# A change to a kernel

A Trainium2 kernel in Tile for eight cores. Each change is traced through the code before it is run; then its result is given, and at the end why.

## The reference

~~~python
import numpy as np
import jax
import jax.numpy as jnp
def _softmax(x, axis=-1):
    return jax.nn.softmax(x, axis=axis)
def _gelu(x):
    return jax.nn.gelu(x, approximate=True)
def _silu(x):
    return jax.nn.silu(x)
def _sigmoid(x):
    return jax.nn.sigmoid(x)
def _layernorm(x, axis=-1, eps=1e-05):
    m = jnp.mean(x, axis=axis, keepdims=True)
    v = jnp.var(x, axis=axis, keepdims=True)
    return (x - m) / jnp.sqrt(v + eps)
def _scatter_add(tgt, idx, src, axis=0):
    return tgt.at[idx].add(src)
def _segment_sum(src, seg, n):
    return jax.ops.segment_sum(src, seg, n)
kernel_name = 'mk_seq_postln_d1_jaxref_r8_eb6085'
def setup_float32(seed: int=0):
    np.random.seed(seed)
    _w = jnp.asarray
    def _L0_attn_setup():
        import jax, jax.numpy as jnp
        import numpy as np
        MAX_DIST = 8
        GUIDANCE_WEIGHT = 0.4
        EPS_MAG = 1e-06
        EPS_COS = 1e-08
        EPS_WSUM = 1e-08
        key = jax.random.key(0)
        k1, k2 = jax.random.split(key)
        embeddings = jax.random.normal(k1, (4, 256, 128), dtype=jnp.float32)
        guidance_trajectories = jax.random.normal(k2, (64, 128), dtype=jnp.float32)
        return {'embeddings': embeddings, 'guidance_trajectories': guidance_trajectories}
    _L0_attn_in = _L0_attn_setup()
    def _L0_ffn_setup():
        import jax, jax.numpy as jnp
        import numpy as np
        B, S, D, F, E = (4, 256, 128, 512, 8)
        LN_EPS = 1e-05
        key = jax.random.key(0)
        ks = jax.random.split(key, 6)
        sc = 0.02
        return {'x': jax.random.normal(ks[0], (B, S, D), dtype=jnp.float32), 'Wr': jax.random.normal(ks[1], (D, E), dtype=jnp.float32) * sc, 'br': jnp.zeros((E,), jnp.float32), 'ln_g': jnp.ones((D,), jnp.float32), 'ln_b': jnp.zeros((D,), jnp.float32), 'W1': jax.random.normal(ks[2], (E, D, F), dtype=jnp.float32) * sc, 'b1': jnp.zeros((E, F), jnp.float32), 'W2': jax.random.normal(ks[3], (E, F, D), dtype=jnp.float32) * sc, 'b2': jnp.zeros((E, D), jnp.float32)}
    _L0_ffn_in = _L0_ffn_setup()
    _d = {'L0_attn_embeddings': _L0_attn_in['embeddings'], 'L0_attn_guidance_trajectories': _L0_attn_in['guidance_trajectories'], 'L0_ffn_Wr': _L0_ffn_in['Wr'], 'L0_ffn_br': _L0_ffn_in['br'], 'L0_ffn_ln_g': _L0_ffn_in['ln_g'], 'L0_ffn_ln_b': _L0_ffn_in['ln_b'], 'L0_ffn_W1': _L0_ffn_in['W1'], 'L0_ffn_b1': _L0_ffn_in['b1'], 'L0_ffn_W2': _L0_ffn_in['W2'], 'L0_ffn_b2': _L0_ffn_in['b2']}
    _x0 = _d['L0_attn_embeddings']
    _d['L0_attn_embeddings'] = jax.random.normal(jax.random.fold_in(jax.random.key(0), 1), (16, 256, 128), dtype=_x0.dtype)
    del _x0
    return _d
def reference_float32(L0_attn_embeddings, L0_attn_guidance_trajectories, L0_ffn_Wr, L0_ffn_br, L0_ffn_ln_g, L0_ffn_ln_b, L0_ffn_W1, L0_ffn_b1, L0_ffn_W2, L0_ffn_b2):
    def _L0_attn_ref(embeddings, guidance_trajectories):
        import jax, jax.numpy as jnp
        import numpy as np
        MAX_DIST = 8
        GUIDANCE_WEIGHT = 0.4
        EPS_MAG = 1e-06
        EPS_COS = 1e-08
        EPS_WSUM = 1e-08
        B, S, D = embeddings.shape
        W = min(MAX_DIST, S - 1)
        diffs = embeddings[:, 1:, :] - embeddings[:, :-1, :]
        pos = jnp.arange(S)[:, None]
        k = jnp.arange(W)[None, :]
        idx = pos - W + k
        valid = (idx >= 0) & (pos >= 1)
        windows = diffs[:, jnp.clip(idx, 0, S - 2), :]
        w = jnp.minimum(pos, W)
        j = k - (W - w)
        lin = jnp.where(w > 1, 0.1 + 0.9 * j / jnp.maximum(w - 1, 1), 0.1)
        pos_weights = jnp.where(valid, lin, 0.0).astype(embeddings.dtype)
        mag = jnp.linalg.norm(windows, axis=-1, keepdims=True)
        is_valid_mag = mag > EPS_MAG
        normed = jnp.where(is_valid_mag, windows / jnp.where(is_valid_mag, mag, 1.0), 0.0)
        mag_weights = jnp.tanh(mag * 2.0)
        combined = pos_weights[None, :, :, None] * mag_weights
        g_norm = jnp.linalg.norm(guidance_trajectories, axis=-1)
        a_norm = jnp.linalg.norm(normed, axis=-1)
        dots = jnp.einsum('bswd,gd->bswg', normed, guidance_trajectories)
        sims = dots / (jnp.maximum(a_norm, EPS_COS)[..., None] * jnp.maximum(g_norm, EPS_COS))
        g_weights = jax.nn.softmax(sims * 2.0, axis=-1)
        influence = jnp.einsum('bswg,gd->bswd', g_weights, guidance_trajectories)
        blended = (1.0 - GUIDANCE_WEIGHT) * normed + GUIDANCE_WEIGHT * influence
        weight_sum = jnp.maximum(combined.sum(axis=2), EPS_WSUM)
        trajectories = (blended * combined).sum(axis=2) / weight_sum
        return trajectories
    def _L0_ffn_ref(x, Wr, br, ln_g, ln_b, W1, b1, W2, b2):
        import jax, jax.numpy as jnp
        import numpy as np
        B, S, D, F, E = (4, 256, 128, 512, 8)
        LN_EPS = 1e-05
        tokens_shape = x.shape[:-1]
        xt = x.reshape(-1, x.shape[-1])
        router_logits = xt @ Wr + br
        router_probs = jax.nn.softmax(router_logits, axis=-1)
        gates = jnp.max(router_probs, axis=-1, keepdims=True)
        idx = jnp.argmax(router_probs, axis=-1)
        onehot = jax.nn.one_hot(idx, E, dtype=xt.dtype)
        mu = jnp.mean(xt, axis=-1, keepdims=True)
        var = jnp.mean(jnp.square(xt - mu), axis=-1, keepdims=True)
        xn = (xt - mu) * jax.lax.rsqrt(var + LN_EPS) * ln_g + ln_b
        h = jnp.einsum('te,td,edf->tf', onehot, xn, W1) + b1[idx]
        h = jax.nn.relu(h)
        y = jnp.einsum('te,tf,efd->td', onehot, h, W2) + b2[idx]
        y = y * gates
        return y.reshape(tokens_shape + (y.shape[-1],))
    x = L0_attn_embeddings
    x = _layernorm(x + _L0_attn_ref(x, L0_attn_guidance_trajectories), axis=-1)
    x = _layernorm(x + _L0_ffn_ref(x, L0_ffn_Wr, L0_ffn_br, L0_ffn_ln_g, L0_ffn_ln_b, L0_ffn_W1, L0_ffn_b1, L0_ffn_W2, L0_ffn_b2), axis=-1)
    return x
_drawn_inputs = setup_float32
def setup_float32(seed=0):
    import zlib
    import numpy as np
    out = dict(_drawn_inputs(seed))
    spreads = {'L0_ffn_br': (0.0, 0.376),
     'L0_ffn_ln_g': (1.0, 0.6),
     'L0_ffn_ln_b': (0.0, 0.8),
     'L0_ffn_b1': (0.0, 0.8),
     'L0_ffn_b2': (0.0, 0.463)}
    factors = {'L0_ffn_Wr': 2.717, 'L0_ffn_W1': 4.831, 'L0_ffn_W2': 3.854}
    for name, (base, spread) in spreads.items():
        noise = np.random.default_rng([zlib.crc32(name.encode()), seed]).standard_normal(out[name].shape)
        drawn = base * np.exp(spread * noise) if base else spread * noise
        out[name] = jnp.asarray(drawn.astype(out[name].dtype))
    for name, factor in factors.items():
        out[name] = (out[name] * factor).astype(out[name].dtype)
    return out
def setup_inputs():
    return {k: jnp.asarray(v).astype(jnp.bfloat16) for k, v in setup_float32(0).items()}
def reference(**inputs):
    out = reference_float32(**{k: v.astype(jnp.float32) for k, v in inputs.items()})
    return jax.tree.map(lambda v: v.astype(jnp.bfloat16), out)
~~~

## The kernel

This version passes the check below.

~~~python
import numpy as np
import ml_dtypes
from concourse import mybir
import concourse.bass as bass
from concourse.libnrt import logical_to_physical_core_id, PhysicalAddress, get_dma_mask_from_physical
F32 = mybir.dt.float32
BF = mybir.dt.bfloat16
U32 = mybir.dt.uint32
ACT = mybir.ActivationFunctionType
ALU = mybir.AluOpType
AX = mybir.AxisListType
def input_shard_spec():
    ax = ("core_a", "core_b", "hbm")
    return {"L0_attn_embeddings": (ax, None, None), "L0_ffn_W1": (ax, None, None), "L0_ffn_b1": (ax, None)}
def _consts():
    bf = ml_dtypes.bfloat16
    at = np.zeros((256, 256), np.float32)
    rs = np.ones(256, np.float32)
    for s in range(1, 256):
        w = min(s, 8)
        rs[s] = 10.0 * (w - 1) if w > 1 else 10.0
        for k in range(w):
            at[s - w + k, s] = (w - 1) + 9 * k if w > 1 else 1.0
    a = at.reshape(128, 2, 128, 2).transpose(0, 1, 3, 2).reshape(128, 512).astype(bf)
    cf = (1e-8 * rs.reshape(128, 2)).astype(np.float32)
    cf = np.concatenate([cf, np.arange(128, dtype=np.float32)[:, None], np.zeros((128, 1), np.float32)], 1)
    return a, cf
ORDER = ((0, 3, 4, 5, 2, 1, 6, 7), (0, 3, 4, 1, 5, 2, 6, 7))
UNITS = (
    ((0, 0, "A"), (0, 1, "A"), (3, 0, "A"), (3, 1, "A"), (4, 0, "A"), (4, 1, "A"), (5, 0, "A"), (5, 1, "A"),
     (1, 0, "A"), (1, 1, "A"), (2, 0, "D"), (2, 1, "A"), (6, 0, "A"), (6, 1, "D"), (7, 0, "A"), (7, 1, "A")),
    ((0, 0, "E"), (3, 0, "A"), (0, 1, "E"), (3, 1, "A"), (4, 0, "A"), (4, 1, "A"), (1, 0, "D"), (1, 1, "A"),
     (5, 0, "A"), (5, 1, "D"), (2, 0, "A"), (2, 1, "D"), (6, 0, "A"), (6, 1, "A"), (7, 0, "D"), (7, 1, "A")),
)
HOW = (
    {0: "V", 3: "V", 4: "V", 5: "Q", 1: "V", 2: "Q", 6: "P", 7: "P"},
    {0: "E", 3: "V", 4: "Q", 1: "V", 5: "P", 2: "V", 6: "P", 7: "P"},
)
AHEAD = 3
def kernel(tc, ins, outs):
    nc = tc.nc
    x, g = ins["L0_attn_embeddings"], ins["L0_attn_guidance_trajectories"]
    out = outs[0]
    V, S, T, P = nc.vector, nc.scalar, nc.tensor, nc.gpsimd
    at_np, cf_np = _consts()
    at_d = nc.inline_tensor(at_np, name="at")
    cf_d = nc.inline_tensor(cf_np, name="cf")
    E = mybir.EngineType
    with (
        tc.sbuf_pool(name="k", bufs=1) as k,
        tc.sbuf_pool(name="w", bufs=2) as w,
        tc.sbuf_pool(name="hsp", bufs=6) as hsp,
        tc.sbuf_pool(name="xmp", bufs=16) as xmp,
        tc.psum_pool(name="pa", bufs=6) as pa,
        tc.psum_pool(name="py", bufs=1) as py,
    ):
        gsb = k.tile([64, 128], BF, name="gsb")
        nc.sync.dma_start(out=gsb[:], in_=g[:, :])
        xt = k.tile([128, 2, 2, 128], BF, name="xt")
        nc.sync.dma_start(out=xt[:], in_=x.rearrange("b (p j) d -> p b j d", j=2))
        warm = k.tile([128, 2], F32, name="warm")
        wr = k.tile([128, 8], BF, name="wr")
        nc.sync.dma_start(out=wr[:], in_=ins["L0_ffn_Wr"][:, :])
        lg = k.tile([128, 2], BF, name="lg")
        nc.sync.dma_start(out=lg[:, 0:1], in_=ins["L0_ffn_ln_g"].rearrange("(p o) -> p o", o=1))
        nc.sync.dma_start(out=lg[:, 1:2], in_=ins["L0_ffn_ln_b"].rearrange("(p o) -> p o", o=1))
        w1 = k.tile([128, 512], BF, name="w1")
        nc.sync.dma_start(out=w1[:], in_=ins["L0_ffn_W1"].rearrange("o d f -> d (o f)"))
        b1 = k.tile([1, 512], BF, name="b1")
        nc.sync.dma_start(out=b1[:], in_=ins["L0_ffn_b1"][:, :])
        atb = k.tile([128, 512], BF, name="atb")
        nc.sync.dma_start(out=atb[:], in_=at_d[:])
        cf = k.tile([128, 4], F32, name="cf_sb")
        nc.sync.dma_start(out=cf[:], in_=cf_d[:])
        brb = k.tile([128, 8], BF, name="brb")
        nc.sync.dma_start(out=brb[:], in_=ins["L0_ffn_br"].rearrange("(o e) -> o e", o=1).broadcast_to([128, 8]))
        b2 = k.tile([8, 128], BF, name="b2")
        nc.sync.dma_start(out=b2[:], in_=ins["L0_ffn_b2"][:, :])
        w2 = k.tile([128, 8, 4, 128], BF, name="w2")
        for q in range(2):
            nc.sync.dma_start(out=w2[:, 4 * q:4 * q + 4], in_=ins["L0_ffn_W2"][4 * q:4 * q + 4].rearrange("e (p c) d -> p e c d", c=4))
        at = atb[:].rearrange("p (a j q) -> p a j q", a=2, j=2)
        epsr, iotap = cf[:, 0:2], cf[:, 2:3]
        ones = k.tile([128, 128], BF, name="ones")
        ident_t = k.tile([128, 128], BF, name="ident")
        shift_t = k.tile([128, 128], BF, name="shift")
        nident_t = k.tile([128, 128], BF, name="nident")
        ident, shift, nident = ident_t[:], shift_t[:], nident_t[:]
        mh = k.tile([128, 8], F32, name="mh")
        xTs = k.tile([128, 2, 2, 132], BF, name="xTs")
        xn = k.tile([128, 2, 2, 128], BF, name="xn")
        every = k.tile([128, 2, 8, 256], BF, name="every")
        junk = k.tile([128, 1024], F32, name="junk")
        gss = k.tile([64, 2], F32, name="gss")
        gn = k.tile([64, 128], BF, name="gn")
        gw = k.tile([128, 2, 72], BF, name="gw")
        gT = k.tile([128, 64], BF, name="gT")
        g4 = k.tile([64, 137], BF, name="g4")
        cw = k.tile([128, 8], F32, name="cw")
        xws = k.tile([128, 2, 2, 8], F32, name="xws")
        brf = k.tile([128, 8], F32, name="brf")
        mm = k.tile([128, 128], BF, name="mm")
        lgf = k.tile([128, 2], F32, name="lgf")
        wp = k.tile([128, 8, 512], BF, name="wp")
        wmine = k.tile([128, 512], BF, name="wmine")
        nrow = k.tile([1, 128], BF, name="nrow")
        yb = [py.tile([128, 2, 128], F32, name=f"yb{h}") for h in range(2)]
        D = [dict() for _ in range(2)]
        def warmup(n, cols=128):
            wm = pa.tile([128, 512], F32, name="wm", tag="A")
            for _ in range(n):
                T.matmul(wm[:, 0:cols], lhsT=ones[:], rhs=(ones[:] if cols == 128 else atb[:, 0:cols]), start=True, stop=True, skip_group_check=True)
        def setup():
            V.memset(ones[:], 1.0)
            V.memset(warm[:], 0.0)
            S.activation(warm[:, 1:2], warm[:, 0:1], ACT.Exp)
            P.affine_select(ident, ones[:], pattern=[[-1, 128]], compare_op=ALU.is_equal, fill=0.0, base=0, channel_multiplier=1)
            P.affine_select(shift, ones[:], pattern=[[-1, 128]], compare_op=ALU.is_equal, fill=0.0, base=-1, channel_multiplier=1)
            P.memset(mh[:], -0.5)
            P.memset(every[:, 1, 1:6, :], 0.0)
            V.tensor_scalar(nident, ident, -1.0, None, ALU.mult)
            V.memset(xTs[:, :, 0, 128:132], 0.0)
            V.memset(xn[:, :, :, 0], 1.0)
            V.memset(g4[:, 128:129], 0.0)
            V.memset(nrow[:], -1.0)
        def gss_():
            V.scalar_tensor_tensor(junk[0:64, 0:128], gsb[:], 1.0, gsb[:], ALU.mult, ALU.mult, accum_out=gss[:, 0:1])
            V.tensor_scalar(gss[:, 0:1], gss[:, 0:1], 1e-16, None, ALU.max)
            P.tensor_tensor(gss[:, 1:2], gss[:, 0:1], mh[0:64, 0:1], ALU.pow)
            V.memset(every[:, 0, 1:6, :], 0.0)
            V.tensor_copy(gw[:, 0, 64:72], wr[:])
            V.tensor_scalar(gw[:, 1, 64:72], wr[:], -1.0, None, ALU.mult)
            V.tensor_scalar(g4[:, 0:128], gsb[:], 0.4, None, ALU.mult)
        def front_pe(h):
            d = D[h]
            d["pd"] = pd = pa.tile([128, 512], F32, name="pd", tag="A")
            d["dif"] = dif = pd[:, 0:256].rearrange("p (j d) -> p j d", j=2)
            T.matmul(dif, lhsT=nident, rhs=xt[:, h], start=True, stop=False, skip_group_check=True)
            for j in range(2):
                T.matmul(dif[:, j], lhsT=(shift if j else ident), rhs=xt[:, h, 1 - j, :], start=False, stop=True, skip_group_check=True)
            d["pt"] = pt = pa.tile([128, 1024], BF, name="pt", tag="A")
            for j in range(2):
                T.transpose(pt[:, 128 * j:128 * j + 128], xt[:, h, j, :], ident)
        def front_ss(h):
            d = D[h]
            dif = d["dif"]
            d["ss"] = ss = w.tile([128, 2], F32, name="ss")
            S.activation(junk[:, 256 * h:256 * h + 128], dif[:, 0], ACT.Square, accum_out=ss[:, 0:1])
            S.activation(junk[:, 256 * h + 128:256 * h + 256], dif[:, 1], ACT.Square, accum_out=ss[:, 1:2])
            V.tensor_copy(xTs[:, h, :, 0:128], d["pt"][:, 0:256].rearrange("p (j q) -> p j q", j=2))
        def front_iv(h):
            d = D[h]
            sc = w.tile([128, 2], F32, name="sc")
            V.tensor_scalar(sc[:], d["ss"][:], 1e-19, None, ALU.max)
            d["iv"] = iv = w.tile([128, 2], F32, name="iv")
            P.tensor_tensor(iv[:], sc[:], mh[:, 0:2], ALU.pow)
        def gprep_a():
            V.tensor_scalar(gn[:], gsb[:], gss[:, 1:2], 2.0, ALU.mult, ALU.mult)
            D[0]["ptg"] = ptg = pa.tile([128, 1024], BF, name="ptg", tag="A")
            T.transpose(ptg[:, 0:64], gn[:], ident[0:64, 0:64])
            T.transpose(ptg[:, 64:128], gsb[:], ident[0:64, 0:64])
        def gprep_b():
            ptg = D[0]["ptg"]
            V.tensor_copy(gw[:, 0, 0:64], ptg[:, 0:64])
            S.mul(gw[:, 1, 0:64], ptg[:, 0:64], -1.0)
            S.copy(gT[:], ptg[:, 64:128])
        def gprep3():
            D[0]["psg"] = psg = pa.tile([128, 512], F32, name="psg", tag="A")
            T.matmul(psg[0:64, 0:8], lhsT=gT[:], rhs=wr[:], start=True, stop=True, skip_group_check=True)
            T.matmul(psg[:, 16:24], lhsT=ones[:], rhs=wr[:], start=True, stop=True, skip_group_check=True)
            for b in range(2):
                for j in range(2):
                    T.matmul(psg[:, 32 + 16 * b + 8 * j:40 + 16 * b + 8 * j], lhsT=xTs[:, b, j, 0:128], rhs=wr[:], start=True, stop=True, skip_group_check=True)
        def gprep4():
            psg = D[0]["psg"]
            V.tensor_scalar(g4[:, 129:137], psg[0:64, 0:8], 0.4, None, ALU.mult)
            V.tensor_scalar(cw[:], psg[:, 16:24], -1.0, None, ALU.mult)
            V.tensor_copy(xws[:].rearrange("p b j e -> p (b j e)"), psg[:, 32:64])
        def mprep():
            V.tensor_scalar(mm[:], ident, lgf[:, 0:1], None, ALU.mult)
            V.tensor_scalar(mm[0:1, :], nrow[:], lgf[0:1, 0:1], None, ALU.mult)
            V.tensor_copy(mm[:, 0:1], lg[:, 1:2])
        def wprep_pe():
            D[0]["pw"] = pw = pa.tile([128, 512], F32, name="pw", tag="A")
            T.matmul(pw[:], lhsT=mm[:], rhs=w1[:], start=True, stop=False)
            T.matmul(pw[:], lhsT=ident[0:1, :], rhs=b1[:], start=False, stop=True)
        def wprep_evac():
            S.copy(wmine[:], D[0]["pw"][:])
        def gather():
            with tc.collective(replica_groups=[list(range(8))], shared_outs=[wp[:]], sems=1) as cc:
                (recv,) = cc.sems
                cc.remote_dma_broadcast_einops(wp[:], wmine[:], remote_sem=recv, repeat="R p f -> S p R f")
                cc.wait_inc(recv, 16, acquire=[wp[:]])
        def attn(h):
            d = D[h]
            dif, pd, ss, iv = d["dif"], d["pd"], d["ss"], d["iv"]
            dw = pd[:, 256:272].rearrange("p (j c) -> p j c", j=2)
            po = pa.tile([128, 512], F32, name="po", tag="A")
            dots = po[:, 0:128].rearrange("p (j c) -> p j c", j=2)
            for j in range(2):
                hi = xTs[:, h, 1, 0:128] if j == 0 else xTs[:, h, 0, 1:129]
                T.matmul(dots[:, j], lhsT=hi, rhs=gw[:, 0, 0:64], start=True, stop=False, skip_group_check=True)
                T.matmul(dots[:, j], lhsT=xTs[:, h, j, 0:128], rhs=gw[:, 1, 0:64], start=False, stop=True, skip_group_check=True)
            for j in range(2):
                hi = xTs[:, h, 1, 0:128] if j == 0 else xTs[:, h, 0, 1:129]
                T.matmul(dw[:, j], lhsT=hi, rhs=gw[:, 0, 64:72], start=True, stop=False, skip_group_check=True)
                T.matmul(dw[:, j], lhsT=xTs[:, h, j, 0:128], rhs=gw[:, 1, 64:72], start=False, stop=True, skip_group_check=True)
            yield
            inv = w.tile([128, 2], F32, name="inv")
            V.scalar_tensor_tensor(inv[:], ss[:], 1e-12, iv[:], ALU.is_gt, ALU.mult)
            mag = w.tile([128, 2], F32, name="mag")
            V.tensor_tensor(mag[:], ss[:], iv[:], ALU.mult)
            nm = w.tile([128, 2], F32, name="nm")
            V.tensor_reduce(nm[:], dots, AX.X, ALU.max, negate=True)
            bi = w.tile([128, 2], F32, name="bi")
            V.tensor_tensor(bi[:], nm[:], inv[:], ALU.mult)
            c = w.tile([128, 2], F32, name="c")
            S.activation(c[:], mag[:], ACT.Tanh, scale=2.0)
            ex = w.tile([128, 2, 64], F32, name="ex")
            den = w.tile([128, 2], F32, name="den")
            for j in range(2):
                S.activation(ex[:, j], dots[:, j], ACT.Exp, bias=bi[:, j:j + 1], scale=inv[:, j:j + 1], accum_out=den[:, j:j + 1])
            yield
            cs = w.tile([128, 2], F32, name="cs")
            V.scalar_tensor_tensor(cs[:], c[:], 0.6, inv[:], ALU.mult, ALU.mult)
            cn = [w.tile([128, 137], BF, name=f"cn{j}") for j in range(2)]
            V.tensor_scalar(cn[0][:, 0:128], dif[:, 0], cs[:, 0:1], None, ALU.mult)
            S.mul(cn[1][:, 0:128], dif[:, 1], cs[:, 1:2])
            for j in range(2):
                P.tensor_copy(cn[j][:, 128:129], c[:, j:j + 1])
            yield
            rd = w.tile([128, 2], F32, name="rd")
            V.reciprocal(rd[:], den[:])
            Q = w.tile([128, 2, 64], BF, name="Q")
            for j in range(2):
                V.tensor_scalar(Q[:, j], ex[:, j], rd[:, j:j + 1], c[:, j:j + 1], ALU.mult, ALU.mult)
            if h:
                yield
            for j in range(2):
                V.tensor_scalar(cn[j][:, 129:137], dw[:, j], cs[:, j:j + 1], None, ALU.mult)
            yield
            ws = po[:, 128:130]
            for j in range(2):
                for a in range(2):
                    T.matmul(ws[:, j:j + 1], lhsT=at[:, a, j], rhs=cn[a][:, 128:129], start=(a == 0), stop=(a == 1), skip_group_check=True)
            paq = pa.tile([128, 512], F32, name="paq", tag="A")
            for a in range(2):
                T.matmul(paq[0:64, 0:256], lhsT=Q[:, a], rhs=at[:, a].rearrange("p j q -> p (j q)"), start=(a == 0), stop=(a == 1))
            aq = w.tile([64, 2, 128], BF, name="aq")
            S.copy(aq[:], paq[0:64, 0:256].rearrange("p (j q) -> p j q", j=2))
            rw = w.tile([128, 2], F32, name="rw")
            V.tensor_tensor(rw[:], ws, epsr, ALU.max)
            V.reciprocal(rw[:], rw[:])
            if h:
                yield
            pn = pa.tile([128, 512], F32, name="pn", tag="A")
            num = pn[:, 0:274].rearrange("p (j c) -> p j c", j=2)
            first = True
            for j in range(2):
                for a in range(2):
                    T.matmul(num[:, j], lhsT=at[:, a, j], rhs=cn[a][:], start=first, stop=False, skip_group_check=True)
                    first = False
            yield
            for j in range(2):
                T.matmul(num[:, j], lhsT=aq[:, j], rhs=g4[:], start=False, stop=True, skip_group_check=True)
            yield
            z = w.tile([128, 2, 128], F32, name="z")
            zw = w.tile([128, 2, 8], F32, name="zw")
            st = w.tile([128, 2, 6], F32, name="st")
            mv = w.tile([128, 2, 2], F32, name="mv")
            for j in range(2):
                V.scalar_tensor_tensor(z[:, j], num[:, j, 0:128], rw[:, j:j + 1], xt[:, h, j, :], ALU.mult, ALU.add)
            yield
            for j in range(2):
                V.bn_stats(st[:, j], z[:, j])
            for j in range(2):
                V.bn_aggr(mv[:, j], st[:, j])
            vv = w.tile([128, 2, 2], F32, name="vv")
            V.tensor_scalar(vv[:, 0], mv[:, :, 1], 1e-5, None, ALU.add)
            V.tensor_scalar(vv[:, 1], mv[:, :, 1], 1.0 + 1e-5, 1e-10, ALU.mult, ALU.add)
            rr = w.tile([128, 2, 2], F32, name="rr")
            P.tensor_tensor(rr[:, 0], vv[:, 0], mh[:, 0:2], ALU.pow)
            P.tensor_tensor(rr[:, 1], vv[:, 1], mh[:, 0:2], ALU.pow)
            for j in range(2):
                V.scalar_tensor_tensor(zw[:, j], num[:, j, 129:137], rw[:, j:j + 1], xws[:, h, j], ALU.mult, ALU.add)
            for j in range(2):
                V.scalar_tensor_tensor(zw[:, j], cw[:], mv[:, j, 0:1], zw[:, j], ALU.mult, ALU.add)
            yield
            lo = w.tile([128, 2, 8], F32, name="lo")
            for j in range(2):
                V.scalar_tensor_tensor(lo[:, j], zw[:, j], rr[:, 0, j:j + 1], brf[:], ALU.mult, ALU.add)
            m8 = w.tile([128, 2, 8], F32, name="m8")
            x8 = w.tile([128, 2, 8], U32, name="x8")
            for j in range(2):
                V.max(m8[:, j], lo[:, j])
            nb = w.tile([128, 1], F32, name="nb")
            xi = w.tile([128, 2], BF, name="xi")
            for j in range(2):
                V.max_index(x8[:, j], m8[:, j], lo[:, j])
            V.scalar_tensor_tensor(nb[:], mv[:, 0, 0:1], -1.0, rr[:, 1, 0:1], ALU.mult, ALU.mult)
            V.tensor_copy(xi[:], x8[:, :, 0])
            S.activation(xn[:, h, 0, 1:128], z[:, 0, 1:128], ACT.Identity, scale=rr[:, 1, 0:1], bias=nb[:])
            V.tensor_scalar(xn[:, h, 1, 1:128], z[:, 1, 1:128], mv[:, 1, 0:1], rr[:, 1, 1:2], ALU.subtract, ALU.mult)
            yield
            pmi = pa.tile([128, 512], F32, name="pmi", tag="A")
            for j in range(2):
                T.matmul(pmi[:, 128 * j:128 * j + 128], lhsT=xi[:, j:j + 1].broadcast_to([128, 128]), rhs=ident, start=True, stop=True, skip_group_check=True)
            pxn = pa.tile([128, 1024], BF, name="pxn", tag="A")
            for j in range(2):
                T.transpose(pxn[:, 128 * j:128 * j + 128], xn[:, h, j], ident)
            d["mis"] = mis = w.tile([128, 256], BF, name="mis")
            S.copy(mis[:], pmi[:, 0:256])
            d["xnT"] = xnT = w.tile([128, 256], BF, name="xnT")
            V.tensor_copy(xnT[:], pxn[:, 0:256])
            d["msk"] = msk = {}
            for e in ORDER[h]:
                m = xmp.tile([128, 256], BF, name="m")
                msk[e] = m
                how = HOW[h][e]
                if how == "V":
                    V.scalar_tensor_tensor(m[:], mis[:], float(e), xnT[:], ALU.is_equal, ALU.mult)
                else:
                    (P if how == "Q" else V).tensor_scalar(m[:], mis[:], float(e), None, ALU.is_equal)
                    if how != "E":
                        P.tensor_tensor(m[:], m[:], xnT[:], ALU.mult)
                if e != ORDER[h][0]:
                    yield
            d["x1"] = x1 = w.tile([128, 2, 128], F32, name="x1")
            for j in range(2):
                P.tensor_scalar(x1[:, j], z[:, j], mv[:, j, 0:1], rr[:, 0, j:j + 1], ALU.subtract, ALU.mult)
            d["ohT"] = ohT = w.tile([8, 256], BF, name="ohT")
            V.tensor_scalar(ohT[:], mis[0:8, :], iotap[0:8], None, ALU.is_equal)
            yield
            ngm = w.tile([128, 2], F32, name="ngm")
            V.tensor_scalar(ngm[:], m8[:, :, 0], -1.0, None, ALU.mult)
            el = w.tile([128, 2, 8], F32, name="el")
            gd = w.tile([128, 2], F32, name="gd")
            for j in range(2):
                S.activation(el[:, j], lo[:, j], ACT.Exp, bias=ngm[:, j:j + 1], accum_out=gd[:, j:j + 1])
            d["gate"] = gate = w.tile([128, 2], F32, name="gate")
            V.reciprocal(gate[:], gd[:])
            yield
        def ffn(h):
            d = D[h]
            xnT, msk = d["xnT"], d["msk"]
            y = yb[h]
            hs = {}
            def second(i):
                e, u, _ = UNITS[h][i]
                last = i == len(UNITS[h]) - 1
                for j in range(2):
                    for c2 in range(2):
                        T.matmul(y[:, j], lhsT=hs[i][:, c2, 128 * j:128 * j + 128], rhs=w2[:, e, 2 * u + c2, :], start=(i == 0 and j == 0 and c2 == 0), stop=(last and c2 == 1), skip_group_check=True)
            for i, (e, u, how) in enumerate(UNITS[h]):
                m = msk[e]
                src = xnT if how == "E" else m
                hp = pa.tile([128, 2, 256], F32, name="hp", tag="A")
                for c2 in range(2):
                    T.matmul(hp[:, c2], lhsT=wp[:, e, 2 * u + c2::4], rhs=src[:], start=True, stop=True, skip_group_check=True)
                hs[i] = hsp.tile([128, 2, 256], BF, name="hs")
                if how == "E":
                    V.scalar_tensor_tensor(hs[i][:], hp[:], 0.0, m[:].rearrange("p (o t) -> p o t", o=1).broadcast_to([128, 2, 256]), ALU.max, ALU.mult)
                elif how == "D":
                    V.tensor_scalar(hs[i][:], hp[:], 0.0, None, ALU.max)
                else:
                    S.activation(hs[i][:], hp[:], ACT.Relu)
                if i == len(UNITS[h]) - 3:
                    for j in range(2):
                        T.matmul(y[:, j], lhsT=d["ohT"][:, 128 * j:128 * j + 128], rhs=b2[:], start=False, stop=False, skip_group_check=True)
                if i >= AHEAD:
                    second(i - AHEAD)
                yield
            for i in range(len(UNITS[h]) - AHEAD, len(UNITS[h])):
                second(i)
                yield
        def tail(h):
            d = D[h]
            y = yb[h]
            x2 = w.tile([128, 2, 128], F32, name="x2")
            st2 = w.tile([128, 2, 6], F32, name="st2")
            mv2 = w.tile([128, 2, 2], F32, name="mv2")
            for j in range(2):
                V.scalar_tensor_tensor(x2[:, j], y[:, j], d["gate"][:, j:j + 1], d["x1"][:, j], ALU.mult, ALU.add)
            for j in range(2):
                V.bn_stats(st2[:, j], x2[:, j])
            for j in range(2):
                V.bn_aggr(mv2[:, j], st2[:, j])
            v3 = w.tile([128, 2], F32, name="v3")
            V.tensor_scalar(v3[:], mv2[:, :, 1], 1e-5, None, ALU.add)
            r3 = w.tile([128, 2], F32, name="r3")
            P.tensor_tensor(r3[:], v3[:], mh[:, 0:2], ALU.pow)
            yield
            nb3 = w.tile([128, 2], F32, name="nb3")
            V.scalar_tensor_tensor(nb3[:], mv2[:, :, 0], -1.0, r3[:], ALU.mult, ALU.mult)
            V.tensor_scalar(every[:, h, 0, 0:128], x2[:, 0], mv2[:, 0, 0:1], r3[:, 0:1], ALU.subtract, ALU.mult)
            S.activation(every[:, h, 0, 128:256], x2[:, 1], ACT.Identity, scale=r3[:, 1:2], bias=nb3[:, 1:2])
            yield
        ov = out.rearrange("(r b) (p j) d -> p b r (j d)", r=8, j=2)
        def send(h):
            with tc.collective(replica_groups=[list(range(8))], shared_outs=[every[:, h]], sems=1, alternate_barrier_sems=not h) as cc:
                recv = cc.sems[0]
                for arm in tc.SwitchCoreId([mybir.EngineType.Pool], n=128):
                    lgc = arm.logical
                    r = lgc % 8
                    tgt = logical_to_physical_core_id(lgc - r, 0, trn_type="TRN2")
                    pa_ = PhysicalAddress.from_phys(tgt)
                    if r:
                        mask = get_dma_mask_from_physical(arm.pa.phys, tgt)
                        cc.remote_dma(every[:, h, r, :], every[:, h, 0, :], remote_sem=recv, pid=pa_.pnc, routing_id=pa_.rid, dma_engine_mask=mask)
                    else:
                        cc.wait_entry_barrier(synchronizes=[every[:, h]])
                        cc.wait_inc(recv, 16 * 3 + 8 * 4, acquire=[every[:, h]])
            nc.sync.dma_start(out=ov[:, h], in_=every[:, h])
        allc = {E.PE, E.Pool, E.DVE, E.Activation}
        gens = {"a": attn(0), "b": attn(1), "f": ffn(0), "F": ffn(1), "t": tail(0)}
        def emit(seq):
            for t in seq.split():
                if t in gens:
                    next(gens[t], None)
                elif t[0] == "w":
                    warmup(int(t[1:]), 512)
                elif t[0] == "*":
                    for _ in gens[t[1]]:
                        pass
        with tc.manual_schedule(engines=allc):
            setup()
            warmup(20)
            gss_()
            front_pe(0)
            gprep_a()
            front_pe(1)
            V.tensor_copy(lgf[:], lg[:])
            front_ss(0)
            front_iv(0)
            gprep_b()
            mprep()
            front_ss(1)
            front_iv(1)
            gens["a"], gens["b"] = attn(0), attn(1)
            emit("a b")
            gprep3()
            wprep_pe()
            emit("a a")
            wprep_evac()
            emit("a")
            gprep4()
            emit("a b")
            P.tensor_copy(brf[:], brb[:])
            P.memset(every[:, :, 6:, :], 0.0)
            gather()
            emit("a b a w9 a a b a b b f f b b a a a f b f b f f f a a a a f f b f f f b f f b f b f b a F f b F f b F f b F t F F F t b F F b *F")
            emit("*t")
        send(0)
        with tc.manual_schedule(engines=allc):
            for _ in tail(1):
                pass
        send(1)
~~~

## The check

Each version is built for the chip and then run in the instruction-level simulator with its race detector on. The run must end, and the outputs must be finite and agree with the reference within bounds. A version can fail by a data race, a semaphore race, a deadlock, NaN or inf, wrong values, a read of memory that it has not written, or a refusal by the build. The simulator fills memory that was never written with NaN and refuses most reads of bytes that still belong to an earlier tile. Tile gives a tile its slot at its first write; tiles of one tag take their slots in the order in which the code first writes them, while other ready work may be reordered; a deadlock over slots is found when the kernel is built. The race detector takes semaphore waits and drains, with what follows from them, as order. Queue order serves between TensorE's matmuls and transposes, except in the row-tile case below; on another engine it does not order a compute instruction's write after an earlier compute instruction's read, whatever the distance. It also counts as data races, when nothing orders them, two engines on one PSUM bank and 32-partition quadrant, reads included; two matmuls from different row tiles of one tiling mode into one bank and quadrant; and two Pool instructions in which different Q7 cores both read or both write the same 16 partitions, the cores being counted from each operand's start partition. A wait on an engine's compute instruction covers its earlier compute instructions. Most reads of SBUF or PSUM bytes last written under another tensor's name are refused, padding included.

## Change 1, to the kernel above

~~~diff
--- before.py
+++ after.py
@@ -312,10 +312,14 @@
             S.copy(mis[:], pmi[:, 0:256])
             d["xnT"] = xnT = w.tile([128, 256], BF, name="xnT")
             V.tensor_copy(xnT[:], pxn[:, 0:256])
+            d["z"], d["mv"], d["rr"], d["lo"], d["m8"] = z, mv, rr, lo, m8
+            yield
+        def masks(h):
+            d = D[h]
+            mis, xnT = d["mis"], d["xnT"]
             d["msk"] = msk = {}
             for e in ORDER[h]:
-                m = xmp.tile([128, 256], BF, name="m")
-                msk[e] = m
+                msk[e] = m = xmp.tile([128, 256], BF, name="m")
                 how = HOW[h][e]
                 if how == "V":
                     V.scalar_tensor_tensor(m[:], mis[:], float(e), xnT[:], ALU.is_equal, ALU.mult)
@@ -323,22 +327,26 @@
                     (P if how == "Q" else V).tensor_scalar(m[:], mis[:], float(e), None, ALU.is_equal)
                     if how != "E":
                         P.tensor_tensor(m[:], m[:], xnT[:], ALU.mult)
-                if e != ORDER[h][0]:
-                    yield
-            d["x1"] = x1 = w.tile([128, 2, 128], F32, name="x1")
-            for j in range(2):
-                P.tensor_scalar(x1[:, j], z[:, j], mv[:, j, 0:1], rr[:, 0, j:j + 1], ALU.subtract, ALU.mult)
-            d["ohT"] = ohT = w.tile([8, 256], BF, name="ohT")
-            V.tensor_scalar(ohT[:], mis[0:8, :], iotap[0:8], None, ALU.is_equal)
-            yield
+                yield
+        def gate(h):
+            d = D[h]
+            lo, m8, z, mv, rr = d["lo"], d["m8"], d["z"], d["mv"], d["rr"]
             ngm = w.tile([128, 2], F32, name="ngm")
             V.tensor_scalar(ngm[:], m8[:, :, 0], -1.0, None, ALU.mult)
             el = w.tile([128, 2, 8], F32, name="el")
             gd = w.tile([128, 2], F32, name="gd")
             for j in range(2):
                 S.activation(el[:, j], lo[:, j], ACT.Exp, bias=ngm[:, j:j + 1], accum_out=gd[:, j:j + 1])
-            d["gate"] = gate = w.tile([128, 2], F32, name="gate")
-            V.reciprocal(gate[:], gd[:])
+            yield
+            rg = w.tile([128, 2], F32, name="rg")
+            V.tensor_tensor(rg[:], rr[:, 0], gd[:], ALU.mult)
+            d["eg"] = eg = w.tile([128, 2], F32, name="eg")
+            V.scalar_tensor_tensor(eg[:], gd[:], 1e-5, gd[:], ALU.mult, ALU.mult)
+            d["ohT"] = ohT = w.tile([8, 256], BF, name="ohT")
+            V.tensor_scalar(ohT[:], d["mis"][0:8, :], iotap[0:8], None, ALU.is_equal)
+            d["x1"] = x1 = w.tile([128, 2, 128], BF, name="x1")
+            for j in range(2):
+                P.tensor_scalar(x1[:, j], z[:, j], mv[:, j, 0:1], rg[:, j:j + 1], ALU.subtract, ALU.mult)
             yield
         def ffn(h):
             d = D[h]
@@ -364,36 +372,33 @@
                     V.tensor_scalar(hs[i][:], hp[:], 0.0, None, ALU.max)
                 else:
                     S.activation(hs[i][:], hp[:], ACT.Relu)
-                if i == len(UNITS[h]) - 3:
-                    for j in range(2):
-                        T.matmul(y[:, j], lhsT=d["ohT"][:, 128 * j:128 * j + 128], rhs=b2[:], start=False, stop=False, skip_group_check=True)
                 if i >= AHEAD:
                     second(i - AHEAD)
                 yield
+            for j in range(2):
+                T.matmul(y[:, j], lhsT=d["ohT"][:, 128 * j:128 * j + 128], rhs=b2[:], start=False, stop=False, skip_group_check=True)
+                T.matmul(y[:, j], lhsT=ident, rhs=d["x1"][:, j], start=False, stop=False, skip_group_check=True)
             for i in range(len(UNITS[h]) - AHEAD, len(UNITS[h])):
                 second(i)
                 yield
         def tail(h):
             d = D[h]
             y = yb[h]
-            x2 = w.tile([128, 2, 128], F32, name="x2")
             st2 = w.tile([128, 2, 6], F32, name="st2")
             mv2 = w.tile([128, 2, 2], F32, name="mv2")
             for j in range(2):
-                V.scalar_tensor_tensor(x2[:, j], y[:, j], d["gate"][:, j:j + 1], d["x1"][:, j], ALU.mult, ALU.add)
-            for j in range(2):
-                V.bn_stats(st2[:, j], x2[:, j])
+                V.bn_stats(st2[:, j], y[:, j])
             for j in range(2):
                 V.bn_aggr(mv2[:, j], st2[:, j])
             v3 = w.tile([128, 2], F32, name="v3")
-            V.tensor_scalar(v3[:], mv2[:, :, 1], 1e-5, None, ALU.add)
+            V.tensor_tensor(v3[:], mv2[:, :, 1], d["eg"][:], ALU.add)
             r3 = w.tile([128, 2], F32, name="r3")
             P.tensor_tensor(r3[:], v3[:], mh[:, 0:2], ALU.pow)
             yield
             nb3 = w.tile([128, 2], F32, name="nb3")
             V.scalar_tensor_tensor(nb3[:], mv2[:, :, 0], -1.0, r3[:], ALU.mult, ALU.mult)
-            V.tensor_scalar(every[:, h, 0, 0:128], x2[:, 0], mv2[:, 0, 0:1], r3[:, 0:1], ALU.subtract, ALU.mult)
-            S.activation(every[:, h, 0, 128:256], x2[:, 1], ACT.Identity, scale=r3[:, 1:2], bias=nb3[:, 1:2])
+            V.tensor_scalar(every[:, h, 0, 0:128], y[:, 0], mv2[:, 0, 0:1], r3[:, 0:1], ALU.subtract, ALU.mult)
+            S.activation(every[:, h, 0, 128:256], y[:, 1], ACT.Identity, scale=r3[:, 1:2], bias=nb3[:, 1:2])
             yield
         ov = out.rearrange("(r b) (p j) d -> p b r (j d)", r=8, j=2)
         def send(h):
@@ -412,7 +417,7 @@
                         cc.wait_inc(recv, 16 * 3 + 8 * 4, acquire=[every[:, h]])
             nc.sync.dma_start(out=ov[:, h], in_=every[:, h])
         allc = {E.PE, E.Pool, E.DVE, E.Activation}
-        gens = {"a": attn(0), "b": attn(1), "f": ffn(0), "F": ffn(1), "t": tail(0)}
+        gens = {"a": attn(0), "b": attn(1), "f": ffn(0), "F": ffn(1), "t": tail(0), "m": masks(0), "M": masks(1), "g": gate(0), "G": gate(1)}
         def emit(seq):
             for t in seq.split():
                 if t in gens:
@@ -448,7 +453,7 @@
             P.tensor_copy(brf[:], brb[:])
             P.memset(every[:, :, 6:, :], 0.0)
             gather()
-            emit("a b a w9 a a b a b b f f b b a a a f b f b f f f a a a a f f b f f f b f f b f b f b a F f b F f b F f b F t F F F t b F F b *F")
+            emit("a b a w9 a a b a b m m b g f f b b m m m f b f b f f f m m m g f f b f f f b f M M f M f M F f M F f M F f M t F F G F M *f F F t F F F G *F")
             emit("*t")
         send(0)
         with tc.manual_schedule(engines=allc):
~~~

### Trace

1. The diff, hunk by hunk.
 - `attn` now ends after `mis` and `xnT`, and saves `z, mv, rr, lo, m8` in `d`. The masks move to a new generator `masks(h)` with one yield per expert.
 - `gate(h)` is new. It computes `ngm, el, gd`, then `rg`, `eg`, `ohT` and a bf16 `x1` scaled by `rg`. The reciprocal and the fp32 `x1` are gone.
 - In `ffn`, the b2 matmuls move to after the unit loop, and an identity matmul of `x1` into `yb{h}` is added.
 - `tail` drops `x2`. `bn_stats` and the two normalising instructions read PSUM `y` directly, and `eg` replaces the constant 1e-5.
 - `gens` gains m, M, g, G, and the long `emit` string is rewritten.

2. Is the algebra still that of the reference? `gd` is the sum of exp(lo - max), so the gate is 1/gd. `rg = rr[:,0]*gd` makes `x1` equal gd times the layernorm. PSUM then holds gd*x1 + ffn + b2, which is gd times the old `x2`. Its variance is gd² times the old one, and `eg = 1e-5*gd*gd` scales the epsilon alike. The result after normalising is unchanged, apart from bf16 rounding of `x1`. The formula is right if `y` is complete at each read.

3. Operand legality. `x1` is written by Pool from SBUF `z`, `mv` and `rg` and touches no PSUM. The `ident` × `x1` matmul is bf16 by bf16, [128,128] into 128 columns. `bn_stats` on `y[:, j]` takes one PSUM input. `rg` and `eg` read only SBUF. Every tag in `w` is written at most twice (h=0 and 1) against `bufs=2`, and `xmp` takes 16 masks against 16 slots. Each bf16 `x1` tile is half the old size, and `x2` is gone. Nothing refuses here.

4. Accumulation bits in `yb{h}`. Only the matmul with `i == 0 and j == 0 and c2 == 0` has start=True. It clears the bank's bits, later columns overwrite on first touch, and the rest add. The `ohT` and `x1` matmuls come after `second(12)` with start=False, so they add. `ohT` has K=8 from partition 0 and `x1` has K=128 from partition 0, so the added pairs do not come from distinct row tiles of one mode. TensorE completes matmuls in program order, by the Trainium skill's TensorE page.

5. PSUM sharing in `tail`: VectorE reads `y[:, 0]` and ScalarE reads `y[:, 1]`. The tile is [128,2,128] fp32, 1 KiB, one bank. The Trainium skill's PSUM page says two readers in one bank and quadrant collide. Tile's bank tracker serialises a same-bank pair of engines within one tensor, so the second read waits for the first.

6. Count `attn` yields. For h=0: dots, ex, cn, dw columns, first num, second num, z, zw, xn, xnT, that is 10. For h=1 two `if h: yield` add 2, giving 12. Tokens before the long string: a five times, b twice. In the string, a6, a7, a8, a9, a10 occur, and b3 to b12, the last just before the f preceding `M M`. So `m` starts after a10 and `M` after b12. `g` and `G` read `d["lo"]` after it is set. No missing key.

7. Do masks precede their units? ORDER[0] = 0,3,4,5,2,1,6,7. m1, m2 come before f1; m3 to m5 before f3; m6 to m8 before f8. f3 needs expert 3 (m2), f9 needs expert 1 (m6), f13 needs expert 6 (m7), f15 needs expert 7 (m8). For h=1, M4 precedes F1; F9 (expert 5, M5), F13 (expert 6, M7) and F15 (expert 7, M8) come later than their masks. All held.

8. Do `ohT` and `x1` exist in time? In `ffn` they are used on the 17th `next`. g2 comes before f8, and G2 comes before `*F`, when F has run 11 steps. Both exist.

9. Slots of `pa` (6, tag A). Around f1 and f2 the long-lived holders are `po` and `paq` of h=1, then `pn` from b7 to b10. Each `hp` is released by its own evacuation, emitted in the same step. At b12 `pmi` and `pxn` are emptied within the step. No step of the long string holds six tiles whose release is emitted later. `hsp` holds about four against 6.

10. Is `y` complete when `tail(0)` reads it? `ffn(0)` yields 16 times in the unit loop and 3 times in the last loop, 19 steps. Step 16 runs unit 15 and `second(12)`. Step 17 runs the `ohT`/`x1` matmuls and `second(13)`. Step 18 runs `second(14)`, and step 19 runs `second(15)`.
 Count f in the new string before the first t: `g f f` gives 2; `m m m f` 3; `b f` 4; `b f f f` 7; `g f f` 9; `b f f f` 12; `b f` 13; `M M f` 14; `M f` 15; then `M F f` three times, 16, 17, 18. Next is `M t`. So 18 steps have run and the 19th has not.
 The old string is a check on the method: `f f`, `f`, `f`, `f f f`, `f f`, `f f f`, `f f`, `f`, `f`, then `F f` three times, giving 19 before t. That closed exactly. The new string is one short.

11. Follow t1. It emits `V.bn_stats(st2[:, j], y[:, j])`, `bn_aggr`, `v3` and `r3`. After it come `F F G F M`, then `*f`, which emits `second(15)`, unit (7,1): `w2[:, 7, 2:4]` times the hidden values of expert 7. Tile takes dependencies in the order of emission, so those matmuls wait for the statistics reads, not the reverse. That is a write after read, ordered, hence no race. PE waits for `bn_stats`, which waits only for `second(14)`, so there is no cycle. On hardware the missing `stop` does not block the read: the skill's PSUM page allows a synchronised read of a partial sum, and its bytes are written.

12. t2, after `*f F F`, reads the complete `y` but applies `mv2` and `r3` from the partial one. For tokens routed elsewhere the masked hidden values are zero, so nothing changes. For expert 7's tokens in the first of each core's two batches, half of the FFN sum is absent from mean and variance.
 Size: layernormed inputs with gain and bias have second moment near 2.7. Hidden variance is about 128 × 0.097² × 2.7 + 0.64 ≈ 3.9, and the FFN output std about 2.4. A gate near 0.3 brings it to about 0.75 beside an `x1` of std 1. Half of 0.56 missing from about 1.56 makes the scale near 10% too large and shifts the mean by some 0.05. Elements of size 2 to 3 are off by 0.2 to 0.3, well above bf16 rounding. All values stay finite.

13. The remaining place, `tail(1)`: `*F` finishes all 19 steps of `ffn(1)` before the second schedule block, so h=1 is complete. `send(0)` follows `*t` as before.

14. Weighing: the one fault is certain on every schedule, since the emission order fixes it. The `t` token comes one `f` too early, so layernorm statistics for h=0 lack unit (7,1). Forecast: the kernel builds and ends without a race, and the outputs of expert-7 tokens in the first batch disagree with the reference. The residual doubt is how loose the bounds are when only about a sixteenth of the tokens is affected.

Verdict before the run: it gives wrong values (chance of passing: 8 in 100).

### Result

The version gave wrong values.

~~~text
AssertionError: relative error 2.524813e-02 > 2e-2
assert 0.025248132155922563 < 0.02
~~~

## Trying a fix

Steps 10 to 12 found this fault. The message's relative error 2.524813e-02 against 2e-2 fits statistics in `tail(0)` that lack `second(15)`, units of expert 7, for one batch. The rewritten `emit` string must supply the 19th `f` before the first `t`.

~~~diff
--- before.py
+++ after.py
@@ -454,5 +454,5 @@
             P.memset(every[:, :, 6:, :], 0.0)
             gather()
-            emit("a b a w9 a a b a b m m b g f f b b m m m f b f b f f f m m m g f f b f f f b f M M f M f M F f M F f M F f M t F F G F M *f F F t F F F G *F")
+            emit("a b a w9 a a b a b m m b g f f b b m m m f b f b f f f m m m g f f b f f f b f M M f M f M F f M F f M F f M f t F F G F M *f F F t F F F G *F")
             emit("*t")
         send(0)
~~~

The added `f` emits `second(15)` before `bn_stats`, so mean, variance and both normalising reads see the same complete `y`. It opens no new `pa` or `hsp` tile, and `*f` then only ends the generator. A remaining risk is that bf16 `x1`, rounded after scaling by `rg`, uses up part of the 2e-2 bound; the overshoot was small and the missing term large, so passing is likely. Chance of passing: 91 in 100.

The patched version passed the check.

The pass confirms that the 19th `f` was the missing step and that the bound leaves room for the bf16 `x1`. This cures the fault and keeps the whole change; the patched version was not run on a chip. It gives up only the placing of `second(15)` after the statistics. Moving the first `t` behind `*f` would mend it too. The try's "units of expert 7" is one unit, `(7, 1, "A")`.

## Why change 1 failed

A read means the writes traced before it. Tile takes dependencies from the order in which Python emits the instructions, a synchronised read of a partial sum is allowed on hardware, and nothing here refused the early `bn_stats`. Before the change the old string ran all 19 steps of `ffn(0)` ahead of `t`. A chip would compute the same wrong statistics.

The trace in hindsight. The forecast before the run was right, by the real cause; step 10 decided it, and its counts of 18 and 19 hold.

Step 9 is false in "Around f1 and f2 the long-lived holders are `po` and `paq` of h=1": their last readers, `rw` and `aq`, are emitted in b6, before f1. Its "about four" for `hsp` is low: five tiles stand while `F` and `f` alternate, still under 6. Its conclusion stands.

Step 12's size estimate rested on the spreads and factors printed in the reference and on a guessed gate. Its 10% on a sixteenth of the tokens gives about 0.1 × √(1/16) = 0.025, close to what was reported. That settles the doubt of step 14: the error exceeds the bound narrowly. The patched version's pass finds no fault in the new algebra, the moved `ohT`/`x1` matmuls or the two engines reading one bank of `y`.

To carry over. When a hand-written interleaving of generators is rewritten, count each generator's steps up to the first consumer of its result. An accumulation read one step early can be ordered, finite and refused by nothing, as here, and then only the comparison with the reference shows it.
